# A change to a kernel

A Trainium2 kernel in raw Bass. Each change is traced through the code before it is run; then its result is given, and at the end why.

## The inputs

From the reference program:

~~~python
kernel_name = 'mk_gnn_resnorm_d2_gnn_r8_f70c3b'
~~~

The reference program's inputs, by name, type and shape:

~~~text
x: float32 [1250, 512]
src: int32 [21250]
dst: int32 [21250]
node_vec1: float32 [1250, 1]
L0_gnn_W1: float32 [512, 1024]
L0_gnn_b1: float32 [1024]
L0_gnn_W2: float32 [1024, 512]
L0_gnn_b2: float32 [512]
L0_gnn_eps: float32 [1]
L1_gnn_f_w1: float32 [64, 16]
L1_gnn_f_b1: float32 [16]
L1_gnn_f_w2: float32 [16, 16]
L1_gnn_f_b2: float32 [16]
L1_gnn_s1_w: float32 [4, 16, 512]
L1_gnn_s1_b: float32 [4, 512]
L1_gnn_b1_w: float32 [4, 16, 512]
L1_gnn_b1_b: float32 [4, 512]
L1_gnn_wq: float32 [4, 512, 512]
L1_gnn_bq: float32 [4, 512]
L1_gnn_wk: float32 [4, 512, 512]
L1_gnn_bk: float32 [4, 512]
L1_gnn_wv: float32 [4, 512, 512]
L1_gnn_bv: float32 [4, 512]
L1_gnn_wo: float32 [4, 512, 512]
L1_gnn_bo: float32 [4, 512]
L1_gnn_s2_w: float32 [4, 16, 512]
L1_gnn_s2_b: float32 [4, 512]
L1_gnn_b2_w: float32 [4, 16, 512]
L1_gnn_b2_b: float32 [4, 512]
L1_gnn_m_w1: float32 [4, 512, 512]
L1_gnn_m_b1: float32 [4, 512]
L1_gnn_m_w2: float32 [4, 512, 512]
L1_gnn_m_b2: float32 [4, 512]
~~~

## The kernel

This version passes the check below. Parts that the changes do not touch are left out, as marked.

~~~python
from contextlib import ExitStack
import numpy as np
import concourse.bass as bass
from concourse import mybir
ALU = mybir.AluOpType
ACT = mybir.ActivationFunctionType
AX = mybir.AxisListType
F32 = mybir.dt.float32
F32R = mybir.dt.float32r
BF16 = mybir.dt.bfloat16
F16 = mybir.dt.float16
I32 = mybir.dt.int32
P = 128
N = 1250
D = 512
# ... lines 16 to 18 left out
H = 4
KD = D // P
NT = -(-N // P)
NP = NT * P
ET = 125
NE = E // ET
# ... lines 25 to 29 left out
BANK = 512
# ... lines 31 to 34 left out
NG = NT // 2
UNITS = [(g, h, s) for g in range(NG) for h in range(H) for s in range(2)]
def rows(t):
    return min(P, N - t * P)
# ... lines 39 to 45 stand in the diff
def l0_jobs():
    jobs = [("XT", t, 0) for t in range(NT)]
    jobs += [("NB", m, g) for g in range(3) for m in range(KD)]
    jobs += [("H", m, g) for g in range(3) for m in range(H1 // P)]
    for job, step in ((("H", 0, 2), "C2"), (("H", 1, 1), "C1")):
        for g in (2, 1, 0):
            jobs = after(jobs, job, (step, g, 0))
    jobs = after(jobs, ("H", 7, 0), ("SIN", 0, 0))
    jobs = after(jobs, ("H", 3, 1), ("EXP", 0, 0))
    return jobs
def turned_and_dense(product, dense, weights):
    jobs = []
    for i in range(NT + 1):
        mine = [(product, i, 0)] if i < NT else []
# ... lines 60 to 88 left out
    for gh in range(2):
# ... lines 90 to 93 left out
class Counts:
    def __init__(self, jobs, before=None):
        self.jobs, self.products, self.before = jobs, [], before
        first = before.next_bank if before else 0
        self.made, self.act_out, self.dve_out, self.bank = {}, {}, {}, {}
        made, act, dve = before.end if before else (0, 0, 0)
        for kind, a, b in jobs:
# ... lines 101 to 121 left out
        self.made, self.act, self.dve, self.block = made, act, dve, block
def gnn_kernel(nc, x_in, src, dst, noise, W1, b1, W2, b2, eps0, f_w1, f_b1, f_w2, f_b2, s1_w, s1_b,
# ... lines 124 to 133 left out
    U = len(UNITS)
    GH = NG * H
# ... lines 136 to 146 left out
    W_IN_BLOCK = {"WO": 3, "M1": 4, "M2": 5, "Q": 6, "K": 7, "V": 8}
# ... lines 148 to 150 left out
        return (6 + KD - 1) * block + W_IN_BLOCK[kind] + 1 + (KD - 1) * (W_IN_BLOCK[kind] >= W_IN_BLOCK["WO"])
    def w_place(kind):
        return (W_IN_BLOCK[kind] + 1) % 2
# ... lines 154 to 159 stand in the diff
        def sb(name, shape, dt=F32):
            return ctx.enter_context(nc.sbuf_tensor(name, shape, dt))
        def sem(name):
# ... lines 163 to 181 stand in the diff
        offset = {}
        for name, size in SLAB:
            offset[name] = base
            base += size
        def at(part, plus, name, shape, dt=F32):
            return nc.alloc_sbuf_tensor_at(name, shape, dt, offset=offset[part] + plus)
        x = at("x", 0, "x", [P, NT, D])
# ... lines 189 to 215 stand in the diff
        x_high = at("w", 0, "x_high", [P, NT, D], F32R)
        x_low = at("x", 0, "x_low", [P, NT, D], F32R)
        mask_out = at("yp", 20480, "mask_out", [P, 2, NP])
        mask_log = at("yp", 30720, "mask_log", [P, 2, NP])
        hidden = at("kh", 0, "hidden", [P, H1 // P, N])
        w1_l0 = at("w", 20480, "w1_l0", [P, KD, H1])
        w2_l0 = at("w", 0, "w2_l0", [P, H1 // P, D])
        x1 = at("v", 0, "x1", [P, NT, D])
        iota_n = at("yp", 0, "iota_n", [P, NP], F16)
# ... lines 225 to 244 left out
        ps = ctx.enter_context(nc.psum_tensor("ps", [P, 8, BANK], F32))
        ps_flat = ps[:].rearrange("p b c -> p (b c)")
        idx_in, x_in_s, small_in, noise_in = sem("idx_in"), sem("x_loaded"), sem("small_in"), sem("noise_in")
        w1_in, w2_in, b2_in = sem("w1_in"), sem("w2_in"), sem("b2_in")
        consts = sem("consts")
# ... lines 250 to 252 left out
        hot_ready, hot_used = sem("hot_ready"), sem("hot_used")
        gap_ready, dst_hot_ready, minus_dst_ready = sem("dst_gap_ready"), sem("dst_hot_ready"), sem("minus_dst_ready")
        counts_out = sem("counts_out")
        cond_dve, cond_act = sem("cond_dve"), sem("cond_act")
        made = sem("product_made")
        act_out, dve_out = sem("copied_by_scalar"), sem("copied_by_vector")
        stat_s, mv_ready, rstd_ready, ve_s, biased = (
            sem("stats_made"), sem("mean_var_ready"), sem("rstd_ready"), sem("ve"), sem("bias_added"))
# ... lines 261 to 267 stand in the diff
        bqk_in, mb1_in, film_in = sem("bq_bk_in"), sem("m_b1_in"), sem("film_in")
        bv_in, bo_in, mb2_in = sem("bv_in"), sem("bo_in"), sem("m_b2_in")
        film_hi, film_ready = sem("film_high"), sem("film_ready")
        q_high, q_ready = sem("q_high"), sem("q_ready")
# ... lines 272 to 284 stand in the diff
            packed = eng.value_load(table[0:1, bass.ds(j, 1)], min_val=0, max_val=2 ** 24 - 1)
            first = eng.snap(packed & (QUADS_AT - 1)).with_bounds(min_val=0, max_val=NE - 1)
            quads = eng.snap((packed >> 8) & (BEFORE_AT // QUADS_AT - 1)).with_bounds(min_val=1, max_val=NE // HOT + 1)
            before = eng.snap(packed >> 14).with_bounds(min_val=0, max_val=NT * (NE // HOT + 1))
            return first, quads, before
        @block.sync
        def _(sp):
            for a, ind in enumerate((src, dst)):
# ... lines 293 to 337 left out
            for t in range(NT):
                sp.wait_ge(l0_ready, t + 1)
                sp.dma_start(x_first[t * P:t * P + rows(t)], x[0:rows(t), t, :]).then_inc(x1_saved, 16)
# ... lines 341 to 346 stand in the diff
                load_mask(0)
# ... lines 348 to 353 stand in the diff
                sp.wait_ge(film_ready, 2 * i + 1)
# ... lines 355 to 366 stand in the diff
                    load_row(1, bo, i + 1, bo_in)
                    load_col(0, bq, i + 1, bqk_in)
                    load_col(1, bk, i + 1, bqk_in)
# ... lines 370 to 373 left out
                if more:
                    sp.wait_ge(made, c.made + wo_m1.made["M1", KD - 1, 2])
                    load_w("Q", wq, i + 1)
                    sp.wait_ge(biased, i * 2 * NT + 2 * NT)
                    sp.wait_ge(h_ready, (i + 1) * 3 * KD)
                    load_row(2, m_b2, i + 1, mb2_in)
# ... lines 380 to 385 stand in the diff
            block_loads(last, False)
            sp.wait_ge(x1_saved, 16 * NT)
            for t in (*range(2, NT), 0, 1):
                if t == 2:
                    sp.wait_ge(summed, L * GH)
# ... lines 391 to 398 left out
        def _(pool):
            nc.gpsimd.memset(ident[:], 0.0).then_inc(consts, 1)
            nc.gpsimd.memset(half[:], -0.5).then_inc(consts, 1)
            nc.gpsimd.memset(edge[:, 0, :], -1.0).then_inc(consts, 1)
            nc.gpsimd.memset(edge[:, 1, :], -1.0).then_inc(consts, 1)
            pool.wait_ge(consts, 4)
            nc.gpsimd.affine_select(out=ident_r[:], in_=ident[:], compare_op=ALU.not_equal, fill=1.0, base=0,
                                    pattern=[[-1, P]], channel_multiplier=1).then_inc(consts, 1)
            nc.gpsimd.iota(iota_n[:], [[1, NP]], base=0, channel_multiplier=0,
                           allow_small_or_imprecise_dtypes=True).then_inc(consts, 1)
# ... lines 409 to 418 stand in the diff
                pool.sem_inc(passed)
                nc.gpsimd.tensor_scalar(ve[0:R, t:t + 1], mv[0:R, t, 1:2], EPS, None, ALU.add).then_inc(ve_s, 1)
                pool.wait_ge(ve_s, n + 1)
                nc.gpsimd.tensor_tensor(rstd[0:R, t:t + 1], ve[0:R, t:t + 1], half[0:R, :], ALU.pow).then_inc(rstd_ready, 1)
            def split_film(n):
                pool.wait_ge(film_in, (n + 1) * 12 * 16)
                pool.sem_inc(passed)
# ... lines 426 to 432 left out
            nc.gpsimd.affine_select(out=film_raw[0:32, 0:D], in_=film_raw[0:32, 0:D], compare_op=ALU.not_equal, fill=1.0,
                                    base=-17, pattern=[[0, D]], channel_multiplier=1).then_inc(padded, 1)
# ... lines 435 to 452 left out
            def add_bias(t, jl, c, row):
                R = rows(t)
                pool.wait_ge(dve_out, c.dve + jl.dve_out["FS", t, 0])
                nc.gpsimd.tensor_tensor(x[0:R, t, :], x[0:R, t, :], row_bias[0:R, row, :], ALU.add).then_inc(biased, 1)
            pool.wait_ge(x1_saved, 16 * NT)
# ... lines 458 to 463 stand in the diff
                nc.gpsimd.tensor_tensor(kh[:, 1, :, tile], q[:, :, tile], kh[:, 0, :, tile].bitcast(F32),
                                        ALU.subtract).then_inc(o_ready, 1)
            def pool_block(c, more):
# ... lines 467 to 472 stand in the diff
                for t in range(NT + 1):
                    if t + 2 < NT:
                        split_head_outputs(t + 2, i)
# ... lines 476 to 479 left out
                if more:
                    pool.wait_ge(made, c.made + wo_m1.made["FB", NT - 1, 0])
                    split_film(2 * i + 2)
                    pool.wait_ge(bo_in, i * 16 + 32)
                    for t in range(NT + 1):
                        if t < NT:
# ... lines 486 to 491 stand in the diff
            for t in (*range(2, NT), 0, 1):
                R = rows(t)
# ... lines 494 to 497 left out
                pool.wait_ge(biased, 2 * L * NT)
                nc.gpsimd.tensor_tensor(x[0:R, t, :], x[0:R, t, :], x1[0:R, t, :], ALU.add).then_inc(added, 1)
# ... lines 500 to 502 left out
        def _(act):
# ... lines 504 to 524 left out
            with act.Fori(0, NT // 2) as jj:
                for place in range(2):
                    j = act.snap(jj * 2 + place)
                    first, quads, before = edge_tiles(act, j)
# ... lines 529 to 557 left out
            def q_part(gh, i, queries_out=None):
                g, h = gh // H, gh % H
                wd = rows(2 * g) + rows(2 * g + 1)
                if gh < 2:
                    act.wait_ge(dve_out, queries_out)
                else:
                    act.wait_ge(scored, i * U + 2 * gh - 2)
                nc.scalar.copy(q_parts[:, gh % 2, 0, 0:wd], q[:, h, g * 2 * P:g * 2 * P + wd]).then_inc(q_high, 1)
            def split_head_outputs(t, i):
                R = rows(t)
                act.wait_ge(head_out, i * GH + (t // 2 + 1) * H)
                nc.scalar.copy(kh[:, 0, :, t * P:t * P + R], q[:, :, t * P:t * P + R]).then_inc(o_high, 1)
            def exp(u, i):
# ... lines 571 to 584 stand in the diff
                        q_part(a, c.block + 1, c.dve + jl.dve_out["Q", KD - 1, 2])
                    elif kind == "W":
# ... lines 587 to 589 left out
                        nc.scalar.copy(w[:, p, 0, :, :], w_raw[:, p, 1, :, :]).then_inc(w_high, 1)
# ... lines 591 to 593 left out
                    elif kind in ON_SCALAR:
                        act.wait_ge(made, c.made + jl.made[kind, a, b])
                        bank = ps[:, jl.bank[kind, a, b], :]
# ... lines 597 to 606 left out
                        else:
# ... lines 608 to 613 left out
                            nc.scalar.activation(relu_out[:, n % 2, 0:cn], bank[:, 0:cn], ACT.Relu,
                                                 bias=col_bias[:, 2, a:a + 1]).then_inc(act_out, 1)
                            act.wait_ge(act_out, c.act + jl.act_out[kind, a, b])
                            nc.scalar.copy(kh[:, 0, a, c0:c0 + cn], relu_out[:, n % 2, 0:cn]).then_inc(h_high, 1)
            def attention(c):
                i = c.block
                for u, (g, h, k) in enumerate(UNITS):
# ... lines 621 to 638 stand in the diff
                        nc.scalar.copy(w[:, p, 0, k, :], w_raw[:, p, 1, k, :]).then_inc(w_high, 1)
            products(qkv0, zero_now, 0)
# ... lines 641 to 648 left out
        def _(dve):
            step = [0]
            def chain(ins):
                step[0] += 1
                ins.then_inc(dv, 1)
                dve.wait_ge(dv, step[0])
# ... lines 655 to 732 left out
            def mask_tile(t):
# ... lines 734 to 738 left out
                nc.vector.tensor_scalar(mask_out[:, t % 2, :], counts[:, t, :], 0.5, NOTHING, ALU.is_lt,
                                        ALU.mult).then_inc(mask_dve, 1)
                dve.wait_ge(mask_dve, 2 * t + 2)
                dve.wait_ge(mask_ln, t + 1)
# ... lines 743 to 755 stand in the diff
                    chain(nc.vector.scalar_tensor_tensor(ph, kk, -part, ph, ALU.mult, ALU.add))
                nc.vector.tensor_scalar(emb[0:32, 0, :], ph, 3.1415925, -3.1415925, ALU.min, ALU.max).then_inc(cond_dve, 1)
                dve.wait_ge(cond_dve, 1)
                chain(nc.vector.scalar_tensor_tensor(kk, emb[0:32, 0, :], -1.0, emb[0:32, 0, :], ALU.mult, ALU.max))
                nc.vector.tensor_scalar(emb[0:32, 1, :], kk, -1.0, float(np.pi / 2), ALU.mult, ALU.add).then_inc(cond_dve, 1)
            def silu():
                dve.wait_ge(dve_out, l0.dve_out["C1", 2, 0])
                dve.sem_inc(cond_dve, 1)
# ... lines 764 to 776 left out
            for kind, a, b in l0.jobs:
# ... lines 778 to 785 left out
                bank = ps[:, l0.bank[kind, a, b], :]
                if kind == "NB":
                    if (a, b) == (0, 0):
                        dve.wait_ge(act_out, l0.act_out["XT", NT - 1, 0])
                    nc.vector.scalar_tensor_tensor(q[:, a, c0:c0 + cn], xT[:, a, c0:c0 + cn], eps1[:, 0:1],
                                                   bank[:, 0:cn], ALU.mult, ALU.add).then_inc(dve_out, 1)
                elif kind == "C1":
                    nc.vector.tensor_scalar(emb[0:16, 0, c0:c0 + cn], bank[0:16, 0:cn], f_bias[:, 0:1], None,
                                            ALU.add).then_inc(dve_out, 1)
                    if a == 2:
                        silu()
                else:
                    nc.vector.tensor_scalar(emb[0:16, 3, c0:c0 + cn], bank[0:16, 0:cn], f_bias[:, 1:2], None,
# ... lines 799 to 811 stand in the diff
                R = rows(t)
                if h == 0:
                    loads = MASK_PLACE.count(MASK_PLACE[t])
# ... lines 815 to 822 stand in the diff
                dve.wait_ge(masked, i * U + u + 1)
                nc.vector.tensor_scalar(small[0:R, u % 2, 1:2], small[0:R, u % 2, 0:1], -1.0, None,
                                        ALU.mult).then_inc(negm_s, 1)
            def head_output(gh, i):
# ... lines 827 to 835 stand in the diff
                    R = rows(a) if kind in ("Y", "N0", "T", "V", "WO", "M2") else P
                    if kind == "W":
# ... lines 838 to 840 left out
                        nc.vector.tensor_tensor(w[:, p, 1, :, :], w_raw[:, p, 1, :, :], w[:, p, 0, :, :].bitcast(F32),
                                                ALU.subtract).then_inc(w_ready, 1)
                        continue
                    if kind == "AV":
                        head_output(GH - 1, c.block)
                        continue
                    if kind == "S0":
                        mask(0, c.block + 1)
                        continue
# ... lines 850 to 856 stand in the diff
                        nc.vector.tensor_scalar(x[0:R, a, :], x[0:R, a, :], mv[0:R, a, 0:1], rstd[0:R, a:a + 1],
                                                ALU.subtract, ALU.mult).then_inc(l0_ready, 1)
                        dve.wait_ge(l0_ready, a + 1)
# ... lines 860 to 866 stand in the diff
                        n = b * KD + a
                        dve.wait_ge(h_high, c.block * 3 * KD + n + 1)
                        nc.vector.tensor_tensor(kh[:, 1, a, c0:c0 + cn], relu_out[:, n % 2, 0:cn],
                                                kh[:, 0, a, c0:c0 + cn].bitcast(F32), ALU.subtract).then_inc(h_ready, 1)
                        continue
                    if kind == "FS":
                        norm_tile(jl, c, before + a if jl is not qkv0 else n0_stats(a), a,
                                  None if jl is qkv0 or a == NT - 1 else before + a + 1)
# ... lines 875 to 880 left out
                    bank = ps[:, jl.bank[kind, a, b], :]
                    mine = c.dve + jl.dve_out[kind, a, b]
# ... lines 883 to 887 left out
                    elif kind == "Q":
# ... lines 889 to 891 left out
                        nc.vector.tensor_scalar(q[:, a, c0:c0 + cn], bank[:, 0:cn], col_bias[:, 0, a:a + 1],
                                                float(P ** -0.5), ALU.add, ALU.mult).then_inc(dve_out, 1)
                    elif kind == "K":
                        c0, cn = GROUPS[b]
                        nc.vector.scalar_tensor_tensor(kh[:, 1, a, c0:c0 + cn], bank[:, 0:cn], col_bias[:, 1, a:a + 1],
                                                       kh[:, 0, a, c0:c0 + cn].bitcast(F32), ALU.add,
                                                       ALU.subtract).then_inc(dve_out, 1)
# ... lines 899 to 906 stand in the diff
                        dve.wait_ge(dve_out, mine)
                        stats(a, y_stats(a))
                    else:
                        second = kind == "M2"
# ... lines 911 to 916 stand in the diff
                        dve.wait_ge(dve_out, mine)
                        stats(a, (2 * c.block + 2 + second) * NT + a)
                        if jl is m2_last and a >= 1:
# ... lines 920 to 925 left out
            def norm_tile(jl, c, n, a, n_next):
# ... lines 927 to 936 left out
                dve.wait_ge(dve_out, c.dve + jl.dve_out["FS", a, 0])
                dve.wait_ge(made, c.made + jl.made["FB", a, 0])
                nc.vector.scalar_tensor_tensor(y[0:R, a % 3, :], y[0:R, a % 3, :], rstd[0:R, a:a + 1],
                                               ps[0:R, jl.bank["FB", a, 0], :], ALU.mult, ALU.add).then_inc(dve_out, 1)
                if n_next is not None:
                    stats_end(a + 1, n_next)
            def attention(c):
# ... lines 944 to 965 stand in the diff
                        nc.vector.tensor_tensor(w[:, p, 1, kk, :], w_raw[:, p, 1, kk, :], w[:, p, 0, kk, :].bitcast(F32),
                                                ALU.subtract).then_inc(w_ready, 1)
# ... lines 968 to 978 left out
        def _(pe):
            mm = nc.tensor.matmul
# ... lines 981 to 992 left out
            for a in range(2):
                nc.tensor.transpose(ps[0:NT, 2 + a, 0:P], span[:, a, :], ident[:])
                mine = nc.tensor.transpose(ps[0:NT, 2 + a, P:NE], span[0:NE - P, 2 + a, :], ident[0:NE - P, 0:NE - P])
# ... lines 996 to 999 left out
            def turn_x(t):
                R = rows(t)
                bank = bank_of(l0, ("XT", t, 0), zero_now)
                for k in range(KD):
                    mine = nc.tensor.transpose(bank[:, k * P:k * P + R], x[0:R, t, k * P:(k + 1) * P], ident[0:R, 0:R])
# ... lines 1005 to 1008 left out
            for a, (value, onto) in enumerate(((0, ident), (1, ident), (1, earlier))):
                mine = mm(ps[0:1, 7, a * NT:(a + 1) * NT], bounds[:, value:value + 1], onto[0:NT, 0:NT], start=True, stop=True)
# ... lines 1011 to 1017 left out
            def count_block(j, place, quads, before):
                pe.wait_ge(counts_out, j + 1)
                def quad(q, first):
                    n = q * HOT
                    for m in range(HOT):
# ... lines 1023 to 1025 left out
                        for i in range(NT):
                            c0 = place * 3 * BANK + i * P
                            mine = mm(ps_flat[:, c0:c0 + P], hot[0:ET, m, i * P:(i + 1) * P], hot[0:ET, m, NP:NP + P],
# ... lines 1029 to 1040 left out
            def neighbour_sums(left, right):
                for kind, a, b in l0.jobs:
                    if kind == "NB":
                        c0, cn = GROUPS[b]
                        bank = bank_of(l0, (kind, a, b), zero_now)
                        for n in range(2):
                            for k in range(NT):
# ... lines 1048 to 1050 left out
                                mine = mm(bank[:, 0:cn], left[n](R, k)[:, a * P:(a + 1) * P], right(counts[0:R, k, c0:c0 + cn]),
# ... lines 1052 to 1059 left out
            for kind, a, b in l0.jobs:
                if kind in STEPS or kind in ("XT", "NB"):
                    continue
                bank = bank_of(l0, (kind, a, b), zero_now)
                if kind == "C1":
# ... lines 1065 to 1067 left out
                    mine = mm(bank[0:16, 0:cn], f_mats[0:64, 0:16], phase[0:64, 0, c0:c0 + cn], start=True, stop=True)
                elif kind == "C2":
                    pe.wait_ge(cond_dve, 4)
                    c0, cn = GROUPS[a]
                    mine = mm(bank[0:16, 0:cn], f_mats[0:16, 16:32], emb[0:16, 2, c0:c0 + cn], start=True, stop=True)
                elif kind == "H":
# ... lines 1074 to 1077 left out
                    for k in range(KD):
                        mine = mm(bank[:, 0:cn], w1_l0[:, k, a * P:(a + 1) * P], q[:, k, c0:c0 + cn],
# ... lines 1080 to 1082 left out
            def three_passes(to, left, right, first=True, final=True):
                for n, (a, b) in enumerate(PARTS):
                    mine = mm(to, left(a), right(b), start=first and n == 0, stop=final and n == 2)
                return mine
            def scores(u, i):
                g, h, k = UNITS[u]
                R = rows(2 * g + k)
                gh = u // 2
                if k == 0:
                    pe.wait_ge(q_ready, i * GH + gh + 1)
                if u >= 1:
                    pe.wait_ge(masked, i * U + u)
                for b, (c0, cn) in enumerate(((0, 512), (512, 512), (1024, 256))):
                    mine = three_passes(ps[0:R, b, 0:cn], lambda n: q_parts[:, gh % 2, n, k * P:k * P + R],
                                        lambda n: kh[:, n, h, c0:c0 + cn])
                mine.then_inc(scored, 1)
# ... lines 1099 to 1111 stand in the diff
                for kind, a, b in jl.jobs:
                    if kind == "AV":
                        for part in range(2):
# ... lines 1115 to 1121 stand in the diff
                    if kind == "WO" and a == 2:
                        pe.wait_ge(head_out, c.block * GH + GH)
                    bank = bank_of(jl, (kind, a, b), c)
                    if kind in ("FS", "FB"):
                        R = rows(a)
                        if a == 0 and kind == "FS":
                            pe.wait_ge(film_ready, norm + 1)
                            if jl is qkv0:
                                pe.wait_ge(cond_dve, 7)
                        c0 = 0 if kind == "FS" else D
                        mine = mm(bank[0:R, :], cond[:, a * P:a * P + R], film[:, c0:c0 + D], start=True, stop=True)
                    elif kind == "Y":
# ... lines 1134 to 1137 left out
                        for k in range(H1 // P):
                            mine = mm(bank[0:R, :], hidden[:, k, a * P:a * P + R], w2_l0[:, k, :], start=(k == 0),
                                      stop=(k == H1 // P - 1))
                    elif kind == "T":
                        R = rows(a)
                        pe.wait_ge(dve_out, c.dve + jl.dve_out["FB", a, 0])
                        for k in range(KD):
                            mine = nc.tensor.transpose(bank[:, k * P:k * P + R], y[0:R, a % 3, k * P:(k + 1) * P],
                                                       ident[0:R, 0:R])
                    elif kind in ("Q", "K", "M1"):
# ... lines 1148 to 1153 left out
                        for k in range(KD):
                            mine = three_passes(bank[:, 0:cn], lambda n: w[:, p, n, k, a * P:(a + 1) * P],
                                                lambda n: yT[:, n, k, c0:c0 + cn], k == 0, k == KD - 1)
                    else:
                        R = rows(a)
                        p = w_place(kind)
                        left = yT if kind == "V" else kh
# ... lines 1161 to 1166 left out
                        for k in range(KD):
                            mine = three_passes(bank[0:R, :], lambda n: left[:, n, k, a * P:a * P + R],
                                                lambda n: w[:, p, n, k, :], k == 0, k == KD - 1)
                    mine.then_inc(made, 1)
            def attention(c):
                i = c.block
                pe.wait_ge(dve_out, c.dve)
                for u, (g, h, k) in enumerate(UNITS):
                    R = rows(2 * g + k)
                    if u + 1 < U:
                        scores(u + 1, i)
# ... lines 1178 to 1194 stand in the diff
                attention(c)
                products(wo_m1, c, 2 * i + 1)
# ... lines 1197 to 1220 left out
~~~

## The check

Each version is built for the chip and then run in the instruction-level simulator with its race detector on. The run must end, and the outputs must be finite and agree with the reference within bounds. A version can fail by a data race, a semaphore race, a deadlock, NaN or inf, wrong values, a read of memory that it has not written, or a refusal by the build. The simulator fills memory that was never written with NaN and refuses most reads of bytes that still belong to an earlier tile.

## Change 1, to the kernel above

~~~diff
--- before.py
+++ after.py
@@ -39,7 +39,8 @@
 ON_SCALAR = ("XT", "H", "M1", "T", "K")
 ON_VECTOR = ("NB", "C1", "C2", "Y", "WO", "FS", "FB", "T", "M2", "Q", "K", "V")
 STEPS = ("W", "OS", "QP", "N0", "SIN", "EXP", "AV", "S0")
-MASK_PLACE = (0, 1, 2, 3, 4, 0, 2, 3, 4, 0)
+MASK_PLACE = (0, 1, 2, 3, 0, 2, 3, 0, 2, 3)
+HALVES = (range(0, NT // 2), range(NT // 2, NT))
 def after(jobs, job, step):
     n = jobs.index(job) + 1
     return jobs[:n] + [step] + jobs[n:]
@@ -154,6 +155,8 @@
     def w_loads(kind, block):
         c = W_IN_BLOCK[kind]
         return 3 * block + ((c + 1) // 2 if c % 2 else c // 2 + 1)
+    x_spill = nc.dram_tensor("x_spill", (NT * P, D), F32, kind="Internal").ap()
+    rec_dram = nc.dram_tensor("rec_dram", (2, 2 * P), F32, kind="Internal").ap()
     x_first = nc.dram_tensor("x_first", (NT * P, D), F32, kind="Internal").ap()
     mask_dram = nc.dram_tensor("mask_dram", (NT, P, NP), F32, kind="Internal").ap()
     with ExitStack() as ctx:
@@ -163,19 +166,21 @@
             return ctx.enter_context(nc.semaphore(name))
         ident_r = sb("ident", [P, P], F32R)
         ident = ident_r[:].bitcast(F32)
-        rep = sb("rep", [P, P])
+        freq = sb("freq", [32, 2])
         stat6 = sb("stat6", [P, NT, 6])
         mv = sb("mv", [P, NT, 2])
         rstd = sb("rstd", [P, NT])
         ve = sb("ve", [P, NT])
         half = sb("half", [P, 1])
+        minus_one = sb("minus_one", [P, 1])
         small = sb("small", [P, 2, 4])
+        rec = sb("rec", [P, 2, 2])
         eps1 = sb("eps1", [P, 1])
         table = sb("table", [1, NT + 1], I32)
         col_bias = sb("col_bias", [P, 3, KD])
         l0_bias = sb("l0_bias", [P, H1 // P])
         f_bias = sb("f_bias", [16, 2])
-        SLAB = [("x", 20480), ("cond", 5024), ("q", 20480), ("kh", 40960), ("v", 20480), ("yp", 40960), ("q_parts", 4096), ("s_first", 5120),
+        SLAB = [("x", 20480), ("v_low", 5120), ("cond", 5024), ("q", 20480), ("kh", 40960), ("v", 20480), ("yp", 40960), ("q_parts", 4096),
                 ("w", 32768), ("y", 6144), ("film", 4096), ("film_raw", 4096), ("row_bias", 6144)]
         base = -(-nc.sbuf_base // 32) * 32
         sb("slab", [P, sum(n for _, n in SLAB) // 4 + 8])
@@ -189,27 +194,38 @@
         cond = at("cond", 0, "cond", [96, N], F32R)
         q = at("q", 0, "q", [P, KD, N])
         kh = at("kh", 0, "kh", [P, 2, KD, NP], F32R)
-        v = at("v", 0, "v", [P, NT, D])
+        v = at("v", 0, "v", [P, NT, D], F32R)
+        v_low = at("x", 5120, "v_low", [P, NT, D], F32R)
+        v_sum = at("x", 5120, "v_sum", [P, NT, D])
         yT = at("yp", 0, "yT", [P, 2, KD, NP], F32R)
-        pT = at("yp", 0, "pT", [P, 2, NT + 1, 2 * P])
+        pT = at("yp", 0, "pT", [P, 2, NT + NT // 2, 2 * P], F32R)
         masks = [at("y", 0, "mask_y", [P, NP]), at("w", 0, "mask_w", [P, NP])] + [
-            at("yp", 22528 + 5120 * n, f"mask_{n}", [P, NP]) for n in range(3)]
+            at("yp", 30720 + 5120 * n, f"mask_{n}", [P, NP]) for n in range(2)]
         q_parts = at("q_parts", 0, "q_parts", [P, 2, 2, 2 * P], F32R)
         w = at("w", 0, "w", [P, 2, 2, KD, D], F32R)
         w_raw = at("w", 0, "w_raw", [P, 2, 2, KD, D])
         s = at("w", 16384, "s", [P, 2 * NP + 8])
-        masked_s = at("w", 26656, "masked_s", [P, NP])
-        s_first = at("s_first", 0, "s_first", [P, NP])
+        masked_s = at("w", 16384, "masked_s", [P, 2, NP])
+        s_first = at("x", 0, "s_first", [P, NP])
+        rep = at("w", 26688, "rep", [P, 2, 2 * P])
         def s_of(u):
             n = u % 2
             return s[0:rows(n + 2 * UNITS[u][0]), n * NP:(n + 1) * NP] if u else s_first[:]
         def masked_of(u):
-            return masked_s[0:rows(u % 2 + 2 * UNITS[u][0]), :] if u else s_first[:]
+            n = u % 2
+            return masked_s[0:rows(n + 2 * UNITS[u][0]), n, :] if u else s_first[:]
+        def turn_bank(half, R):
+            return ps_flat[:, (3 + 2 * half) * BANK:(3 + 2 * half) * BANK + NT // 2 * P].rearrange("p (t r) -> p t r", r=P)[:, :, 0:R]
+        def sums(gh, wd):
+            return ps[:, 7, gh % 2 * 2 * P:gh % 2 * 2 * P + wd]
+        def turned_places(gh, half):
+            first = HALVES[half][0]
+            return slice(first + half * (gh % 2) * (NT // 2), first + half * (gh % 2) * (NT // 2) + NT // 2)
         y = at("y", 0, "y", [P, 3, D])
         film = at("film", 0, "film", [96, 2 * D], F32R)
         film_raw = at("film_raw", 0, "film_raw_t", [96, 2 * D])
         row_bias = at("row_bias", 0, "row_bias_t", [P, 3, D])
-        relu_out = v[:, 0:2, :]
+        relu_out = at("v", 0, "relu_out", [P, 2, D])
         counts = at("kh", 0, "counts", [P, NT, NP])
         phase = at("yp", 20480, "phase", [64, 2, N])
         xT = at("q", 0, "xT", [P, KD, N])
@@ -261,7 +277,7 @@
         x_high_done, x_split, x_whole = sem("x_high"), sem("x_split"), sem("x_whole_again")
         l0_twice, l0_ready = sem("x_twice"), sem("l0_normed")
         mask_ln, mask_dve, mask_ready, mask_saved = sem("mask_ln"), sem("mask_dve"), sem("mask_ready"), [sem(f"mask_saved_{n}") for n in range(2)]
-        mask_in = [sem(f"mask_in_{n}") for n in range(5)]
+        mask_in = [sem(f"mask_in_{n}") for n in range(4)]
         padded, tails_clear = sem("padding_cleared"), sem("tails_clear")
         w_in = [sem("w_in_first"), sem("w_in_second")]
         w_high, w_ready = sem("w_high"), sem("w_ready")
@@ -272,13 +288,15 @@
         o_high, o_ready = sem("o_high"), sem("o_ready")
         h_high, h_ready = sem("h_high"), sem("h_ready")
         scored, masked, negm_s, exp_done = sem("scored"), sem("masked"), sem("neg_max"), sem("exp_done")
-        den_s, rep_ready = sem("denominator"), sem("reciprocal_spread")
-        turned, pT_out, summed, head_out = sem("turned"), sem("weights_out"), sem("summed"), sem("head_out")
+        den_s, rec_ready, rec_saved, rep_in = sem("denominator"), sem("reciprocal"), sem("reciprocal_saved"), sem("reciprocal_spread")
+        v_high, v_ready = sem("v_high"), sem("v_ready")
+        x_spilled, x_back = sem("x_spilled"), [sem(f"x_back_{t}") for t in range(NT)]
+        turned, p_high, p_ready, summed, head_out = sem("turned"), sem("weights_high"), sem("weights_ready"), sem("summed"), sem("head_out")
         x1_saved, x1_in, x1_late, added, y_out, out_s = sem("x1_saved"), sem("x1_in"), sem("x1_late"), sem("x1_added"), sem("y_out"), sem("out_written")
         passed = sem("passed_waits")
         block = ctx.enter_context(nc.Block())
         EXACT = 4096
-        CONSTS = 11
+        CONSTS = 12
         QUADS_AT, BEFORE_AT = 2 ** 8, 2 ** 14
         TILES_DONE = 13
         def edge_tiles(eng, j):
@@ -341,6 +359,12 @@
             load_w("K", wk, 0)
             def load_mask(t):
                 sp.dma_start(masks[MASK_PLACE[t]][:], mask_dram[t]).then_inc(mask_in[MASK_PLACE[t]], 16)
+            def spill_x(i):
+                for t in range(NT):
+                    sp.wait_ge(biased, i * 2 * NT + t + 1)
+                    sp.dma_start(x_spill[t * P:t * P + rows(t)], x[0:rows(t), t, :]).then_inc(x_spilled, 16)
+            def reload_x(t):
+                sp.dma_start(x[0:rows(t), t, :], x_spill[t * P:t * P + rows(t)]).then_inc(x_back[t], 16)
             def attention_loads(jl, c, i):
                 sp.wait_ge(made, c.made + jl.made["Q", KD - 1, 2])
                 load_w("V", wv, i)
@@ -348,6 +372,7 @@
                 sp.wait_ge(made, c.made + jl.made["K", KD - 1, 2])
                 load_w("WO", wo, i)
                 load_mask(1)
+            spill_x(0)
             attention_loads(qkv0, zero_now, 0)
             def block_loads(c, more):
                 i = c.block
@@ -355,12 +380,19 @@
                 load_film(i, s2_w, s2_b, b2_w, b2_b)
                 sp.wait_ge(made, c.made)
                 for t in range(2, NT):
-                    if t >= 5:
+                    if t == 4:
+                        sp.wait_ge(turned, i * U + 1)
+                        reload_x(0)
+                        reload_x(1)
+                    if t >= 4:
                         old = max(n for n in range(t) if MASK_PLACE[n] == MASK_PLACE[t])
                         sp.wait_ge(masked, i * U + UNITS.index((old // 2, H - 1, old % 2)) + 1)
                     load_mask(t)
                 sp.wait_ge(turned, i * U + U)
                 load_w("M1", m_w1, i)
+                sp.wait_ge(summed, i * GH + GH)
+                for t in range(2, NT):
+                    reload_x(t)
                 if more:
                     sp.wait_ge(biased, i * 2 * NT + NT)
                     load_row(0, bv, i + 1, bv_in)
@@ -380,6 +412,7 @@
                     load_col(2, m_b1, i + 1, mb1_in)
                     sp.wait_ge(made, c.made + m2_qkv.made["M2", NT - 1, 0])
                     load_w("K", wk, i + 1)
+                    spill_x(i + 1)
                     attention_loads(m2_qkv, c, i + 1)
             with sp.Fori(0, L - 1) as i:
                 block_loads(now(i, sp), True)
@@ -409,10 +442,11 @@
             nc.gpsimd.iota(tl_i32[:], [[1, NE]], base=0, channel_multiplier=0).then_inc(consts, 1)
             nc.gpsimd.iota(edge_of_i[:], [[P, 2]], base=0, channel_multiplier=P).then_inc(consts, 1)
             nc.gpsimd.memset(earlier[:], 1.0).then_inc(consts, 1)
-            pool.wait_ge(consts, CONSTS - 2)
+            pool.wait_ge(consts, CONSTS - 3)
             nc.gpsimd.affine_select(out=earlier[:], in_=earlier[:], compare_op=ALU.is_gt, fill=0.0, base=0,
                                     pattern=[[1, NT]], channel_multiplier=-1).then_inc(consts, 1)
-            nc.gpsimd.iota(rep[0:32, 0:1].bitcast(I32), [[0, 1]], base=1, channel_multiplier=1).then_inc(consts, 1)
+            nc.gpsimd.memset(minus_one[:], -1.0).then_inc(consts, 1)
+            nc.gpsimd.iota(freq[:, 0:1].bitcast(I32), [[0, 1]], base=1, channel_multiplier=1).then_inc(consts, 1)
             def rstd_of(t, n):
                 R = rows(t)
                 pool.wait_ge(mv_ready, n + 1)
@@ -458,6 +492,41 @@
             pool.wait_ge(bo_in, 16)
             for t in range(NT):
                 add_bias(t, qkv0, zero_now, 1)
+            def q_part(gh, i):
+                g, h = gh // H, gh % H
+                wd = rows(2 * g) + rows(2 * g + 1)
+                pool.wait_ge(q_high, i * GH + gh + 1)
+                nc.gpsimd.tensor_tensor(q_parts[:, gh % 2, 1, 0:wd], q[:, h, g * 2 * P:g * 2 * P + wd],
+                                        q_parts[:, gh % 2, 0, 0:wd].bitcast(F32), ALU.subtract).then_inc(q_ready, 1)
+            def reciprocals(gh, i):
+                g = gh // H
+                for k in range(2):
+                    R = rows(2 * g + k)
+                    pool.wait_ge(exp_done, i * U + 2 * gh + k + 1)
+                    pool.sem_inc(passed)
+                    nc.gpsimd.tensor_scalar(small[0:R, k, 3:4], small[0:R, k, 2:3], 0.5, None, ALU.max).then_inc(den_s, 1)
+                    pool.wait_ge(den_s, i * U + 2 * gh + k + 1)
+                    nc.gpsimd.tensor_tensor(rec[0:R, gh % 2, k:k + 1], small[0:R, k, 3:4], minus_one[0:R, :],
+                                            ALU.pow).then_inc(rec_ready, 1)
+                    pool.wait_ge(rec_ready, i * U + 2 * gh + k + 1)
+                    pool.sem_inc(passed)
+                    nc.gpsimd.dma_start(rec_dram[gh % 2, k * P:k * P + R].rearrange("(p o) -> p o", o=1),
+                                        rec[0:R, gh % 2, k:k + 1]).then_inc(rec_saved, 16)
+            def spread_reciprocals(gh, i):
+                g = gh // H
+                wd = rows(2 * g) + rows(2 * g + 1)
+                pool.wait_ge(rec_saved, (i * GH + gh + 1) * 32)
+                pool.sem_inc(passed)
+                if gh >= 2:
+                    pool.wait_ge(head_out, i * GH + gh - 1)
+                pool.sem_inc(passed)
+                nc.gpsimd.dma_start(rep[:, gh % 2, 0:wd], rec_dram[gh % 2:gh % 2 + 1, 0:wd].broadcast_to([P, wd])).then_inc(rep_in, 16)
+            def pool_attention(i):
+                for gh in range(GH):
+                    reciprocals(gh, i)
+                    if gh + 2 < GH:
+                        q_part(gh + 2, i)
+                    spread_reciprocals(gh, i)
             def split_head_outputs(t, i):
                 tile = slice(t * P, t * P + rows(t))
                 pool.wait_ge(o_high, i * NT + t + 1)
@@ -467,6 +536,7 @@
                 i = c.block
                 pool.wait_ge(made, c.made)
                 split_film(2 * i + 1)
+                pool_attention(i)
                 pool.wait_ge(mb2_in, i * 16 + 16)
                 split_head_outputs(0, i)
                 split_head_outputs(1, i)
@@ -486,6 +556,10 @@
                             rstd_of(t, (2 * i + 3) * NT + t)
                         if t >= 1:
                             add_bias(t - 1, m2_qkv, c, 1)
+                    for gh in range(2):
+                        q_part(gh, i + 1)
+            for gh in range(2):
+                q_part(gh, 0)
             with pool.Fori(0, L - 1) as i:
                 pool_block(now(i, pool), True)
             pool_block(last, False)
@@ -571,14 +645,17 @@
                 g, h, k = UNITS[u]
                 R = rows(2 * g + k)
                 act.wait_ge(negm_s, i * U + u + 1)
-                if u >= 3:
-                    act.wait_ge(turned, i * U + u - 1)
+                if u >= 2:
+                    act.wait_ge(rec_ready, i * U + u - 1)
                 act.sem_inc(passed)
                 to = s_first[:] if u == 0 else s[0:R, bass.ds(p_place + (u % 2) * NP, NP)]
                 nc.scalar.activation(to, masked_of(u), ACT.Exp, bias=small[0:R, u % 2, 1:2],
                                      accum_out=small[0:R, u % 2, 2:3]).then_inc(exp_done, 1)
             def products(jl, c, norm):
                 for kind, a, b in jl.jobs:
+                    if kind == "V":
+                        act.wait_ge(dve_out, c.dve + jl.dve_out[kind, a, b])
+                        nc.scalar.copy(v[0:rows(a), a, :], v_sum[0:rows(a), a, :]).then_inc(v_high, 1)
                     if kind == "S0":
                         exp(0, c.block + 1)
                     if kind == "QP":
@@ -621,18 +698,16 @@
                     gh = u // 2
                     if k == 1 and gh + 2 < GH:
                         q_part(gh + 2, i)
+                    R = rows(2 * g + k)
+                    act.wait_ge(turned, i * U + u + 1)
+                    for half in range(2):
+                        nc.scalar.copy(pT[:, 0, turned_places(gh, half), k * P:k * P + R], turn_bank(half, R)).then_inc(p_high, 1)
                     if u + 1 < U:
                         exp(u + 1, i)
                     if u == U - 1:
                         act.wait_ge(scored, i * U + U)
                         split_head_outputs(0, i)
                         split_head_outputs(1, i)
-                    R = rows(2 * g + k)
-                    act.wait_ge(turned, i * U + u + 1)
-                    if gh >= 2 and k == 0:
-                        act.wait_ge(head_out, i * GH + gh - 1)
-                    turn = ps_flat[:, 3 * BANK:3 * BANK + (NT + 1) * P].rearrange("p (t r) -> p t r", r=P)
-                    nc.scalar.copy(pT[:, gh % 2, :, k * P:k * P + R], turn[:, :, 0:R]).then_inc(pT_out, 1)
                     if 0 <= u - U // 2 < KD:
                         p, k = w_place("WO"), u - U // 2
                         act.wait_ge(w_in[p], w_loads("WO", i) * 16)
@@ -743,13 +818,13 @@
                 nc.vector.tensor_tensor(mask_out[:, t % 2, :], mask_out[:, t % 2, :], mask_log[:, t % 2, :],
                                         ALU.add).then_inc(mask_ready, 1)
             def noise_phases():
-                freq = rep[0:32, 1:2]
-                chain(nc.vector.tensor_copy(freq, rep[0:32, 0:1].bitcast(I32)))
-                chain(nc.vector.tensor_scalar(freq, freq, float(np.float32(2.0 * np.pi / 16)), None, ALU.mult))
+                step_of = freq[:, 1:2]
+                chain(nc.vector.tensor_copy(step_of, freq[:, 0:1].bitcast(I32)))
+                chain(nc.vector.tensor_scalar(step_of, step_of, float(np.float32(2.0 * np.pi / 16)), None, ALU.mult))
                 dve.wait_ge(noise_in, 16)
                 dve.wait_ge(made, l0.made["NB", KD - 1, 2])
                 ph, kk = phase[0:32, 0, :], phase[0:32, 1, :]
-                chain(nc.vector.tensor_scalar(ph, ph, freq, None, ALU.mult))
+                chain(nc.vector.tensor_scalar(ph, ph, step_of, None, ALU.mult))
                 chain(nc.vector.tensor_scalar(kk, ph, float(1.0 / (2.0 * np.pi)), ROUND, ALU.mult, ALU.add))
                 chain(nc.vector.tensor_scalar(kk, kk, ROUND, None, ALU.subtract))
                 for part in TWO_PI:
@@ -799,13 +874,21 @@
                                             ALU.add).then_inc(dve_out, 1)
                     if a == 2:
                         condition_parts()
-            nc.vector.memset(v[:, NT - 1, :], 0.0).then_inc(tails_clear, 1)
-            def q_part(gh, i):
-                g, h = gh // H, gh % H
-                wd = rows(2 * g) + rows(2 * g + 1)
-                dve.wait_ge(q_high, i * GH + gh + 1)
-                nc.vector.tensor_tensor(q_parts[:, gh % 2, 1, 0:wd], q[:, h, g * 2 * P:g * 2 * P + wd],
-                                        q_parts[:, gh % 2, 0, 0:wd].bitcast(F32), ALU.subtract).then_inc(q_ready, 1)
+            nc.vector.memset(v[:, NT - 1, :].bitcast(F32), 0.0).then_inc(tails_clear, 1)
+            nc.vector.memset(v_low[:, NT - 1, :].bitcast(F32), 0.0).then_inc(tails_clear, 1)
+            def v_low_part(t, i):
+                dve.wait_ge(v_high, i * NT + t + 1)
+                R = rows(t)
+                nc.vector.tensor_tensor(v_low[0:R, t, :], v_sum[0:R, t, :], v[0:R, t, :].bitcast(F32),
+                                        ALU.subtract).then_inc(v_ready, 1)
+            def weights_low(u, i):
+                gh, k = u // 2, u % 2
+                R = rows(2 * (gh // H) + k)
+                for half in range(2):
+                    places = turned_places(gh, half)
+                    dve.wait_ge(p_high, (i * U + u) * 2 + half + 1)
+                    nc.vector.tensor_tensor(pT[:, 1, places, k * P:k * P + R], turn_bank(half, R),
+                                            pT[:, 0, places, k * P:k * P + R].bitcast(F32), ALU.subtract).then_inc(p_ready, 1)
             def mask(u, i):
                 g, h, k = UNITS[u]
                 t = 2 * g + k
@@ -815,8 +898,8 @@
                     nth = MASK_PLACE[:t + 1].count(MASK_PLACE[t])
                     dve.wait_ge(mask_in[MASK_PLACE[t]], i * 16 * loads + 16 * nth)
                 dve.wait_ge(scored, i * U + u + 1)
-                if u >= 1:
-                    dve.wait_ge(exp_done, i * U + u)
+                if u >= 2:
+                    dve.wait_ge(turned, i * U + u - 1)
                 dve.sem_inc(passed)
                 nc.vector.tensor_tensor_reduce(masked_of(u), ps_flat[0:R, 0:NP], masks[MASK_PLACE[t]][0:R, :],
                                                1.0, LOWEST, ALU.add, ALU.max, small[0:R, u % 2, 0:1]).then_inc(masked, 1)
@@ -827,9 +910,9 @@
                 g, h = gh // H, gh % H
                 wd = rows(2 * g) + rows(2 * g + 1)
                 dve.wait_ge(summed, i * GH + gh + 1)
-                dve.wait_ge(pT_out, i * U + 2 * gh + 2)
-                nc.vector.tensor_tensor(q[:, h, g * 2 * P:g * 2 * P + wd], ps[:, 6 + gh % 2, 0:wd],
-                                        pT[:, gh % 2, NT, 0:wd], ALU.mult).then_inc(head_out, 1)
+                dve.wait_ge(rep_in, (i * GH + gh + 1) * 16)
+                nc.vector.tensor_tensor(q[:, h, g * 2 * P:g * 2 * P + wd], sums(gh, wd),
+                                        rep[:, gh % 2, 0:wd], ALU.mult).then_inc(head_out, 1)
             def products(jl, c, norm):
                 before = (norm + 1) * NT
                 for kind, a, b in jl.jobs:
@@ -850,7 +933,6 @@
                     if kind == "OS":
                         continue
                     if kind == "QP":
-                        q_part(a, c.block + 1)
                         continue
                     if kind == "N0":
                         dve.wait_ge(rstd_ready, y_stats(a) + 1)
@@ -860,7 +942,7 @@
                         stats(a, n0_stats(a))
                         if a == NT - 1:
                             nc.vector.memset(kh[:, :, :, N:NP].bitcast(F32), 0.0).then_inc(tails_clear, 1)
-                            dve.wait_ge(tails_clear, 2)
+                            dve.wait_ge(tails_clear, 3)
                         continue
                     if kind == "M1":
                         c0, cn = GROUPS[b]
@@ -899,8 +981,11 @@
                     elif kind == "V":
                         if a == 0:
                             dve.wait_ge(bv_in, c.block * 16 + 32)
-                        nc.vector.tensor_tensor(v[0:R, a, :], bank[0:R, :], row_bias[0:R, 0, :],
+                            dve.wait_ge(x_spilled, (c.block + 2) * NT * 16)
+                        nc.vector.tensor_tensor(v_sum[0:R, a, :], bank[0:R, :], row_bias[0:R, 0, :],
                                                 ALU.add).then_inc(dve_out, 1)
+                        if a >= 1:
+                            v_low_part(a - 1, c.block + 1)
                     elif kind == "Y":
                         dve.wait_ge(l0_twice, 2 * a + 2)
                         nc.vector.tensor_tensor(x[0:R, a, :], bank[0:R, :], x[0:R, a, :], ALU.add).then_inc(dve_out, 1)
@@ -911,6 +996,8 @@
                         if jl is m2_last:
                             dve.wait_ge(added, (a - 2) % NT + 1)
                         dve.wait_ge(biased, (2 * c.block + second) * NT + a + 1)
+                        if not second:
+                            dve.wait_ge(x_back[a], c.block * 16 + 16)
                         nc.vector.tensor_tensor(x[0:R, a, :], bank[0:R, :], x[0:R, a, :], ALU.add).then_inc(dve_out, 1)
                         if jl is not m2_last and a >= 1:
                             continue
@@ -944,22 +1031,13 @@
                 i = c.block
                 for u, (g, h, k) in enumerate(UNITS):
                     R = rows(2 * g + k)
-                    dve.wait_ge(exp_done, i * U + u + 1)
-                    nc.vector.tensor_scalar(small[0:R, u % 2, 2:3], small[0:R, u % 2, 2:3], 0.5, None,
-                                            ALU.max).then_inc(den_s, 1)
-                    dve.wait_ge(den_s, (i * U + u) * 2 + 1)
-                    nc.vector.reciprocal(small[0:R, u % 2, 3:4], small[0:R, u % 2, 2:3]).then_inc(den_s, 1)
-                    dve.wait_ge(den_s, (i * U + u) * 2 + 2)
-                    if u >= 1:
-                        dve.wait_ge(turned, i * U + u)
-                    nc.vector.tensor_scalar(rep[0:R, :], ident[0:R, :], 0.0, small[0:R, u % 2, 3:4], ALU.mult,
-                                            ALU.add).then_inc(rep_ready, 1)
                     if u + 1 < U:
                         mask(u + 1, i)
-                    if k == 1 and u // 2 + 2 < GH:
-                        q_part(u // 2 + 2, i)
+                    if u == 0:
+                        v_low_part(NT - 1, i)
                     if k == 1 and u >= 2:
                         head_output(u // 2 - 1, i)
+                    weights_low(u, i)
                     if 1 <= u - U // 2 <= KD:
                         p, kk = w_place("WO"), u - U // 2 - 1
                         dve.wait_ge(w_high, w_parts("WO", i) - KD + 1 + kk)
@@ -1099,13 +1177,21 @@
             def weigh(gh, part, i):
                 g, h = gh // H, gh % H
                 wd = rows(2 * g) + rows(2 * g + 1)
+                weights = (i * U + 2 * gh + 1) * 2 + part + 1
+                pe.wait_ge(p_high, weights)
                 if part == 0:
-                    pe.wait_ge(pT_out, i * U + 2 * gh + 2)
-                    if gh >= 2:
-                        pe.wait_ge(head_out, i * GH + gh - 1)
-                for t in range(5 * part, 5 * part + 5):
-                    mine = mm(ps[:, 6 + gh % 2, 0:wd], v[:, t, h * P:(h + 1) * P], pT[:, gh % 2, t, 0:wd],
-                              start=(t == 0), stop=(t == NT - 1))
+                    if gh == 0:
+                        pe.wait_ge(v_ready, i * NT + NT)
+                    if gh >= 1:
+                        pe.wait_ge(head_out, i * GH + gh)
+                place = turned_places(gh, part).start - HALVES[part][0]
+                for n, (a, b) in enumerate(((1, 0), (0, 0), (0, 1))):
+                    if b == 1:
+                        pe.wait_ge(p_ready, weights)
+                    for t in HALVES[part]:
+                        left = (v, v_low)[a][:, t, h * P:(h + 1) * P]
+                        mine = mm(sums(gh, wd), left, pT[:, b, place + t, 0:wd], start=(n == 0 and t == 0),
+                                  stop=(n == 2 and t == NT - 1))
                 if part == 1:
                     mine.then_inc(summed, 1)
             def products(jl, c, norm):
@@ -1115,7 +1201,7 @@
                             weigh(GH - 1, part, c.block)
                     if kind == "S0":
                         pe.wait_ge(dve_out, c.dve + jl.dve_out["V", NT - 4, 0])
-                        pe.wait_ge(tails_clear, 2)
+                        pe.wait_ge(tails_clear, 3)
                         scores(0, c.block + 1)
                     if kind in STEPS:
                         continue
@@ -1178,17 +1264,17 @@
                     if u >= 2:
                         weigh(u // 2 - 1, k, i)
                     pe.wait_ge(exp_done, i * U + u + 1)
-                    pe.wait_ge(rep_ready, i * U + u + 1)
-                    if u >= 1:
-                        pe.wait_ge(pT_out, i * U + u)
-                    turn = ps_flat[:, 3 * BANK:]
-                    for t in range(NT):
-                        if u:
-                            nc.tensor.transpose(turn[:, t * P:t * P + R].bitcast(F32R),
-                                                s_of(u)[:, t * P:(t + 1) * P].bitcast(F32R), ident_r[0:R, 0:R])
-                        else:
-                            nc.tensor.transpose(turn[:, t * P:t * P + R], s_of(u)[:, t * P:(t + 1) * P], ident[0:R, 0:R])
-                    nc.tensor.transpose(turn[:, NT * P:NT * P + R], rep[0:R, :], ident[0:R, 0:R]).then_inc(turned, 1)
+                    for half, tiles in enumerate(HALVES):
+                        turn = turn_bank(half, R)
+                        if u >= 1:
+                            pe.wait_ge(p_ready, (i * U + u - 1) * 2 + half + 1)
+                        for t in tiles:
+                            if u:
+                                mine = nc.tensor.transpose(turn[:, t - tiles[0], :].bitcast(F32R),
+                                                           s_of(u)[:, t * P:(t + 1) * P].bitcast(F32R), ident_r[0:R, 0:R])
+                            else:
+                                mine = nc.tensor.transpose(turn[:, t - tiles[0], :], s_of(u)[:, t * P:(t + 1) * P], ident[0:R, 0:R])
+                    mine.then_inc(turned, 1)
             products(qkv0, zero_now, 0)
             with pe.Fori(0, L - 1) as i:
                 c = now(i, pe)
~~~

### Trace

1. The hunks, in order.
- `MASK_PLACE` goes from five places to four; `HALVES` is new.
- New DRAM tensors `x_spill` and `rec_dram`; `rep` leaves its own allocation; `freq`, `minus_one`, `rec` are added; the slab swaps `s_first` for `v_low`.
- `v` becomes F32R; `v_low`/`v_sum` lie at x+5120; `pT` has 15 places by 2 parts; `masked_s` lies on `s`; `s_first` at x+0; `rep` at w+26688.
- PSUM: turned weights in banks 3-4 and 5-6, sums in bank 7.
- New semaphores; `CONSTS` 12.
- Sync: spill and reload of x. Pool: `q_part`, reciprocals, spreading by DMA. Scalar: V high copy, two weight copies. Vector: V low, weights low, new mask waits. Tensor: three-pass weighing, half-wise transposes.

2. Space. `x` (20480) plus `v_low` (5120) holds the view at 5120 of 20480 bytes exactly: 25600. The slab sum is unchanged, since 5120 replaced 5120. `pT` is 2·15·256·4 = 30720 bytes, and the first mask in `yp` starts at 30720; the second ends at 40960. `CONSTS - 3` is 9, the old `CONSTS - 2`, so the extra memset is counted. These fit.

3. Does x survive being overlaid? `spill_x` waits `biased` at i·20+t+1. In the first round these are the ten `add_bias` calls; each block with a next round adds twenty, so the next round's counts agree. V waits `x_spilled` at (block+2)·160, which is 160 for block -1. Tiles 0 and 1 (bytes 0-4095) return after `turned` i·U+1, when `s_first` has been transposed. Tiles 2-9 return after `summed` i·GH+GH, when the last read of `v_low` is over. WO waits `x_back[a]`. Spill before reload is carried through V's wait, `dve_out`, the tensor engine and `turned`.

4. Are the tails written? Tile 9 has 98 rows. Both `v` and `v_low` get a memset of tile 9, and `pe.wait_ge(tails_clear, 3)` covers both plus the memset of `kh`. Partitions 98-127 therefore hold zeros.

5. `pT` reuse. Half 0 always uses places 0-4; half 1 uses 5-9 or 10-14. At u=2 the tensor engine issues `weigh(0, 0)` and then the transposes with `turned` 3; the Scalar copy into half 0 waits for that. Half 1 of gh=2 is written after `turned` 5, behind `weigh(0, 1)` at u=3. Matmuls complete in program order, so no reader is overtaken.

6. PSUM. Transposes of u+1 into a half wait `p_ready` u·2+half+1, and Vector's subtraction itself waits `p_high`, so both readers have finished. Scalar on banks 5-6 beside Vector on 3-4 is no collision. Sums share bank 7: `weigh(gh, 0)` waits `head_out` i·GH+gh, so the preceding head has been evacuated. The Trainium skill says a first matmul clears the written bits of the whole bank; here only one group is open, and `start` comes once, at n=0, t=0. Which banks the products after attention take is left out.

7. Scores buffers. `masked_of(u)` and `s` share a slot; `mask(u)` waits `turned` i·U+u-1, which is unit u-2 transposed. exp(u) waits `rec_ready` i·U+u-1, so Pool has used `small[..., 2:3]` of u-2. The removed `exp_done` wait guarded a single `masked_s`, now doubled.

8. Does waiting form a cycle? `weigh(gh, 0)` at u=2gh+2 needs `head_output(gh-1)`, issued by Vector at u=2gh+1, which needs `weigh(gh-1, 1)` at u=2gh+1 and the spread reciprocals of gh-1, fed by exp 2gh-1. Everything needed lies earlier. No cycle shows.

9. `rep` at w+26688, 2048 bytes, ends at 28736. Who else has those bytes? `w_raw` is [P, 2, 2, 4, 512] in fp32: place stride 16384, part stride 8192. Place 1, part 1 is bytes 24576-32767. M1 has `W_IN_BLOCK` 4, and `(4 + 1) % 2` gives place 1. The raw weights arrive in part 1, as `w_raw[:, p, 1, :, :]` in the split shows. So `load_w("M1", ...)` covers all of `rep`.

10. What orders that load against `rep`? SP waits only `sp.wait_ge(turned, i * U + U)`, met when unit 39's transposes finish. Among the uses of `rep` then still due:
- `head_output(18)`, on Vector at u=39: it needs `summed` 19 from `weigh(18, 1)`, and its read is in no chain to `turned` 40. The transposes at u=39 wait `exp_done` 40 and `p_ready` of unit 38 only.
- `spread_reciprocals(19)`, whose Pool DMA writes `rep[:, 1, :]` after `exp_done` 40, two Pool operations, and a DRAM round trip.
- `head_output(19)`, in the `AV` step, which waits `rep_in` and `summed`, with `weigh(19, ...)` still to run after `turned` 40.

SP waits for `summed` only after the M1 load. Thus a DMA write of M1 rows meets a DMA write and a Vector read of the same bytes with no order. The old code was safe at this wait because `s` and `masked_s`, in those bytes, were finished by the transposes, and `rep` lay elsewhere. The body of `load_w` is left out, but no printed line waits for `head_out` before this load.

11. `rec_dram`, two rows. Row 0 is read by the spread DMA of gh=0 and rewritten by `reciprocals(2)`. Pool's intervening waits are `rec_saved` for gh=1 and `exp_done` 5; `head_out` is first waited for at gh=2's spread, after the rewrite. exp(4) follows `mask(4)`, which Vector issues ahead of `head_output(0)`, so `rep_in` is not implied. The Trainium skill says that sharing a DMA queue does not order two DMAs' completion. In practice the gap is long, so this is the weaker suspicion.

12. Weighing: spaces, counts, tails and PSUM hold. The `rep`/M1 overlap happens in every block, on every schedule the semaphores allow, and the last reciprocals are always due after `turned` 40. On a chip wrong values could follow too; in the simulator the race detector meets the overlapping accesses first. Forecast: a data race on SBUF.

Verdict before the run: it fails with a data race (chance of passing: 7 in 100).

### Result

The version failed with a data race.

~~~text
RaceCondition: Single-core race (core 0)
WRITE(w_raw_64) without proper synchronization with prior op READ(rep_68) which is DVE instruction #770, but this WRITE is only synchronized with DVE instructions through #769. The current op is SDMA packets on HWDGE queue of SP (qSPDynamicHW) engines 0,1,2,3,4,5,6,7,8,9,10,11,12,13,14,15 (#92 on engine 0).
Prior Instruction I-5553 : DVE TensorTensor wait:S[reciprocal_spread]>=R[DVE_tmp_5550] out=[dt.float32@q_51_set+3524:[[5000, 128], [1, 226]]] in=[dt.float32@ps_set+3584:[[4096, 128], [1, 226]], dt.float32@rep_68_set:[[512, 128], [1, 226]]] op=AluOpType.mult  update:S[head_out]++1
Current Instruction I-292 :  SP DMACopy out=[dt.float32@w_raw_64_set+6144:[[8192, 128], [512, 4], [1, 512]], R64[SP_bcreg0_lo:SP_bcreg0_hi]] in=[dt.float32@in_L1_gnn_m_w1_dram_set:R[SP_tmp_290][[512, 128], [65536, 4], [1, 512]], R64[SP_bcreg0_lo:SP_bcreg0_hi]] queue=qSPDynamicHW mode=Copy oob_is_err=True cce_op=AluOpType.bypass single_packet=False ant_dge_precooked=True  update:S[w_in_second]+=16
~~~

## Trying a fix

Steps 9 and 10 found it: `rep_68` lies under `w_raw_64`, whose M1 load (I-292) is unordered against head_output's read (I-5553, DVE #770). `rep` needs bytes idle throughout attention. Row 0 of `row_bias` fits; its `bv` reload then waits `head_out`. Step 11's unordered `rec_dram` reuse needs `rep_in`.

~~~diff
--- before.py
+++ after.py
@@ -208,5 +208,5 @@
         masked_s = at("w", 16384, "masked_s", [P, 2, NP])
         s_first = at("x", 0, "s_first", [P, NP])
-        rep = at("w", 26688, "rep", [P, 2, 2 * P])
+        rep = at("row_bias", 0, "rep", [P, 2, 2 * P])
         def s_of(u):
             n = u % 2
@@ -396,4 +396,5 @@
                 if more:
                     sp.wait_ge(biased, i * 2 * NT + NT)
+                    sp.wait_ge(head_out, i * GH + GH)
                     load_row(0, bv, i + 1, bv_in)
                     load_row(1, bo, i + 1, bo_in)
@@ -516,4 +517,6 @@
                 g = gh // H
                 wd = rows(2 * g) + rows(2 * g + 1)
+                pool.wait_ge(rep_in, (i * GH + gh) * 16)
+                pool.sem_inc(passed)
                 pool.wait_ge(rec_saved, (i * GH + gh + 1) * 32)
                 pool.sem_inc(passed)
~~~

`rep` fills exactly the 2048 bytes of row 0. Scalar sees the last V addition before exp(1), which precedes the first spread; the next `bv` load follows all heads. M1 is issued before that new wait, so no cycle shows. Waiting for the previous spread orders both `rep_in` and `rec_dram` reuse. The remaining risk is a left-out use of row 0 or a fault later than the reported one. Chance of passing: 66 in 100.

The patched version passed the check.

The run confirms that the M1 load no longer meets `rep`; it was not run on a chip. The patch cures that fault by giving `rep` other bytes and by holding the `bv` load for the last head. "Step 11's unordered `rec_dram` reuse needs `rep_in`" is likely false: Pool already waits for `rec_saved` 64, whose increments on all 16 engines follow the first spread. The `rep_in` wait also keeps a later spread's increments out of Vector's wait for the one before, which the same ordered increments likely do already. No run tested that hunk alone.

## Why change 1 failed

The rule, stated by the message and by the Trainium skill, is that unsynchronised accesses to the same memory are a hazard. Before the change `rep` had its own allocation, so `sp.wait_ge(turned, i * U + U)` had only the former occupants of those bytes to cover. On hardware the values could be wrong: `head_output(19)` needs `weigh(19, ...)`, issued after the last transposes, while M1 may already be overwriting `rep` (not run).

The trace in hindsight. The forecast was right; steps 9 and 10 decided it, naming the load, `head_output(18)` and the missing wait.

Step 12 is false in "the last reciprocals are always due after `turned` 40": they and the last transposes both follow `exp_done` 40, unordered with each other. Only `head_output(19)` is always later. Its "on every schedule the semaphores allow" is too strong as well: the two are unordered in every block, but the semaphores also allow a late M1 load that starts after `head_output(19)`. Step 10's "then still due" overstates the first two uses likewise.

Step 11's list, "`rec_saved` for gh=1 and `exp_done` 5", is short: `exp_done` 3 and 4 and `q_high` 4 also intervene. Its "In practice the gap is long" is a guess. `rec_saved` 64 likely closes that doubt: on Pool's DMAs all 16 engines post ordered increments, after the spread of gh=0. The patched version adds a `rep_in` wait there, so its pass does not settle whether the lines needed one. The run of change 1 had no such wait and went past that rewrite, as far as `head_output(18)`, and the race it reported was another.

Steps 6 and 10 noted left-out lines.

To carry over. When a buffer is moved onto bytes that others use, recompute the byte range of each load or write that can reach them, and check that it is ordered against the new buffer's reads and writes, not only against those of the former occupants.
